# A change to a kernel

A Trainium2 kernel in raw Bass for eight cores. Each change is traced through the code before it is run; then its result is given, and at the end why.

## The inputs

The reference program's inputs, by name, type and shape, before any split over the cores:

~~~text
x: float32 [32, 512, 512]
cond_1024: float32 [32, 512]
mask_BxS_bk0: bool [32, 512]
L0_cond_ada_w: float32 [512, 1536]
L0_cond_ada_b: float32 [1536]
L0_cond_ssm_w1: float32 [512, 512]
L0_cond_ssm_b1: float32 [512]
L0_cond_ssm_w2: float32 [512, 512]
L0_cond_ssm_b2: float32 [512]
L0_cond_bwd_w1: float32 [512, 512]
L0_cond_bwd_b1: float32 [512]
L0_cond_bwd_w2: float32 [512, 512]
L0_cond_bwd_b2: float32 [512]
L0_cond_ffada_w: float32 [512, 1536]
L0_cond_ffada_b: float32 [1536]
L0_cond_ff_w1: float32 [512, 1024]
L0_cond_ff_b1: float32 [1024]
L0_cond_ff_w2: float32 [1024, 512]
L0_cond_ff_b2: float32 [512]
~~~

## The kernel

This version passes the check below. Parts that the changes do not touch are left out, as marked.

~~~python
from contextlib import ExitStack
import concourse.bass as bass
from concourse import mybir
F32 = mybir.dt.float32
BF16 = mybir.dt.bfloat16
F32R = mybir.dt.float32r
U32 = mybir.dt.uint32
I32 = mybir.dt.int32
ALU = mybir.AluOpType
ACT = mybir.ActivationFunctionType
AX = mybir.AxisListType
CORES = 8
P = 128
EPS = 1e-6
DMA = 16
CAP = 288
def build(nc, x, cond, mask, ada_w, ada_b, ssm_w1, ssm_b1, ssm_w2, ssm_b2, bwd_w1, bwd_b1, bwd_w2, bwd_b2,
          ffada_w, ffada_b, ff_w1, ff_b1, ff_w2, ff_b2, out):
    B, S, D = x.shape
    T = B * S
    C = T // P
    K = D // P
    J = 4
    W = J * P
    N = C // J
    LAST = N - 1
    PER = P // B
    HID = ff_w1.shape[1]
    M = HID // P
    HALF = M // 2
    G = 3
    SLOTS = G * P
    GROUP = [min(P, CAP - P * g) for g in range(G)]
    RING = 3
    NOT_MASKED = float(4 * T)
    TURN_AFTER = [2, 3, 4, 5]
    LATE_TURN_AFTER = [3, 4, 5, 6]
    GATE_AFTER, ADD_AFTER = [0, 2, 4, 5], [1, 3, 4, 6]
    assert HID == 2 * D and K == HALF == J and C == N * J and P % B == 0 and B * K == P and SLOTS - P < CAP <= SLOTS <= W
    ctx = ExitStack()
    with ctx:
        def sb(name, shape, dt=F32):
            return ctx.enter_context(nc.sbuf_tensor(name, shape, dt))
        def sem(name):
            return ctx.enter_context(nc.semaphore(name))
        w1_hi, w1_lo = sb("w1_hi", [P, K, HID], F32R), sb("w1_lo", [P, K, HID], F32R)
        w2_hi, w2_lo = sb("w2_hi", [P, M, D], F32R), sb("w2_lo", [P, M, D], F32R)
        with nc.sbuf_tensor("early", [P, 2 * K * D + P], F32) as first:
# ... lines 49 to 57 left out
        gate_b, gate_b2 = [table_b[:, i, :] for i in range(2)]
        scaleT, shiftT = sb("scaleT", [P, K, B]), sb("shiftT", [P, K, B])
        with nc.sbuf_tensor("finding", [P, 3 * W], F32) as finding, nc.sbuf_tensor("exact", [P, W], F32R) as exact:
            pass
# ... lines 62 to 71 left out
        upto, before, ones = halves[:, 0:P], halves[:, P:2 * P], halves[:, 2 * P:3 * P]
# ... lines 73 to 77 left out
        b1_b, b1_a = columns[:, 0:M], columns[:, M:2 * M]
        scale_col, shift_col = columns[:, 2 * M:2 * M + K], columns[:, 2 * M + K:2 * M + 2 * K]
        mask_u8 = sb("mask_u8", [P, C], mask.dtype)
        mask_bf, mask_f = sb("mask_bf", [P, C], BF16), sb("mask_f", [P, C])
# ... lines 82 to 93 left out
        ps_o = [ctx.enter_context(nc.psum_tensor(f"ps_o{j}", [P, 512], F32)) for j in range(J)]
        ps_h = [ctx.enter_context(nc.psum_tensor(f"ps_h{i}", [P, 512], F32)) for i in range(2)]
        ps_x = [ctx.enter_context(nc.psum_tensor(f"ps_x{i}", [P, 512], F32)) for i in range(2)]
        norm_d = nc.dram_tensor("norm_rows", [P * J, D], F32).ap()
        ssm_d = nc.dram_tensor("ssm_rows", [CAP, D], F32).ap()
        mid_d = nc.dram_tensor("mid_rows", [T, D], F32).ap()
# ... lines 100 to 116 left out
        silu_done, cond_turned, siluT_ready, columns_turned, columns_ready = (
            sem("silu_done"), sem("cond_turned"), sem("siluT_ready"), sem("columns_turned"), sem("columns_ready"))
        first_done, kept, mods_done, tables_ready, gate_b2_ready, b2_summed = (
            sem("first_done"), sem("kept"), sem("mods_done"), sem("tables_ready"), sem("gate_b2_ready"),
            sem("b2_summed"))
        w1_hi_ready, w1_lo_ready, w2_hi_ready, w2_lo_ready = (
# ... lines 123 to 133 left out
        so_copied, so_turned = sem("so_copied"), sem("so_turned")
        pick_ready, spread_ready, parts_done, parts_ready = (
            sem("pick_ready"), sem("spread_ready"), sem("parts_done"), sem("parts_ready"))
        class Pipe:
            def __init__(self, tag):
# ... lines 139 to 156 left out
        block = ctx.enter_context(nc.Block())
        last_halves = [(ps_o[J - 1][:, 0:D // 2], slice(0, D // 2)), (ps_x[0][:, 0:D // 2], slice(D // 2, D))]
        def wait_alone(eng, semaphore, value):
            eng.wait_ge(semaphore, value)
            eng.sem_inc(waited, 1)
        def x_tile(t):
            return x_sb[:, J * (t % 2):J * (t % 2) + J, :]
        def outside(eng):
            eng.wait_ge(counts_ready, 1)
            return eng.value_load(counts[0:1, 0:1], min_val=0, max_val=T * T)
        def to_all(vec):
            return vec.rearrange("(o d) -> o d", o=1).to_broadcast([P, vec.shape[0]])
        def to_rows(vec):
            return vec.rearrange("(o d) -> o d", o=1).to_broadcast([B, vec.shape[0]])
        def third(w, c):
            return w.rearrange("(k p) (c n) -> c p k n", p=P, c=3)[c]
        def w1_cut(w, m):
            return w[:, :, P * m:P * m + P]
        def raw_w1(m):
            return raw[:, m // HALF, :, P * (m % HALF):P * (m % HALF) + P]
        def raw_w2(m):
            return raw[:, 2 + m // HALF, m % HALF, :]
        def ring_w1(ring, i):
            return ring[:, i % RING, :].rearrange("p (k n) -> p k n", k=K)
        def ring_raw(i):
            part = [3, 0, 1, 2][i // HALF]
            if i < M:
                return raw[:, part, :, P * (i % HALF):P * (i % HALF) + P]
            return raw[:, part, i % HALF, :]
        xa, xc, over, ssm_rows = raw[:, 2, :, :], raw[:, 2, 0:G, :], raw[:, 3, :, :], raw[:, 0, 0:G, :]
        thirds = [x_tile(1), xhat[:, :, :], raw[:, 0, :, :], raw[:, 1, :, :]]
        tables = [gate_b, scale_a, shift_a, gate_a]
        third_banks = [ps_o[0], ps_o[1], ps_x[0], ps_x[1]]
        @block.sync
        def _(sp):
# ... lines 192 to 199 left out
            def w1_columns(w):
                return w.rearrange("(k p) n -> p k n", p=P)
            def w2_rows(w):
                return w.rearrange("(m p) n -> p m n", p=P)
# ... lines 204 to 209 left out
            def load_x(t):
                sp.dma_start(x_tile(t), x_cols[:, J * t:J * t + J, :]).then_inc(x_in[t - 1], DMA)
# ... lines 212 to 215 left out
            def load_third(i, w, c):
                sp.dma_start(thirds[i], third(w, c)).then_inc(third_in[i], DMA)
# ... lines 218 to 240 left out
            def store_out(t):
                sp.wait_ge(b.out_ready, J * t + J)
                sp.dma_start(out_cols[:, J * t:J * t + J, :], x_tile(t)).then_inc(out_stored[t], DMA)
# ... lines 244 to 262 left out
            def all_stored():
                sp.wait_ge(out_stored[2], DMA)
                sp.wait_ge(out_stored[LAST], DMA * (J - 1 + len(last_halves)))
# ... lines 266 to 290 left out
            def count_up(to, pattern, base, per_partition):
                nc.gpsimd.iota(to, pattern=pattern, base=base, channel_multiplier=per_partition,
                               allow_small_or_imprecise_dtypes=True).then_inc(consts_set, 1)
# ... lines 294 to 304 left out
            def power(pipe, t):
                for i, (first, end) in enumerate(((0, J - 1), (J - 1, J))):
                    pool.wait_ge(pipe.var_ready, 2 * t + i + 1)
                    nc.gpsimd.tensor_tensor(out=rstd[:, first:end], in0=var_eps[:, first:end],
                                            in1=minus_half[:, first:end], op=ALU.pow).then_inc(pipe.rstd_ready, 1)
# ... lines 310 to 353 left out
        def _(act):
# ... lines 355 to 363 left out
            def load_table(func):
                act.wait_ge(consts_set, 1)
                nc.scalar.activation(spare[:, :], minus_half[:, 0:1], func)
            def cut(to, of):
                return nc.scalar.activation(to, of, ACT.Copy)
            def cut_w1(m):
                cut(w1_cut(w1_hi, m), raw_w1(m)).then_inc(w1_hi_ready, 1)
            def cut_w2(m):
                act.wait_ge(w2_in[m // HALF], DMA)
                cut(w2_hi[:, m, :], raw_w2(m)).then_inc(w2_hi_ready, 1)
            def cut_input(pipe, ready, t, banks=(0, 1, 0, 1), of=ps_x, width=W, chunks=range(K)):
                for k in chunks:
                    act.wait_ge(ready, K * t + k + 1)
                    cut(y_hi[:, k, 0:width], of[banks[k]][:, 0:width]).then_inc(pipe.y_hi_ready, 1)
            def cut_hidden(pipe, s, b1, func, width=W, between=lambda m: None):
                for m in range(M):
                    act.wait_ge(pipe.h_summed, M * s + m + 1)
                    if m >= 2:
                        act.wait_ge(pipe.h_lo_ready, M * s + m - 1)
                    summed = ps_h[m % 2][:, 0:width]
                    nc.scalar.activation(whole[:, m % 2, 0:width], summed, func, bias=b1[:, m:m + 1])
                    nc.scalar.activation(h_hi[:, m, 0:width], summed, func, bias=b1[:, m:m + 1]
                                         ).then_inc(pipe.h_hi_ready, 1)
                    between(m)
            load_table(ACT.Gelu_apprx_tanh)
            for i in range(2):
                act.wait_ge(parts_done, i + 1)
                for part in (slice(0, D // 2), slice(D // 2, D)):
                    cut(whole[:, i, part], ps_x[i][:, part]).then_inc(parts_ready, 1)
            act.wait_ge(w1_in[0], DMA)
            cut_w1(0)
# ... lines 395 to 401 left out
            def cut_weights(m):
                for i in (2 * m, 2 * m + 1):
                    if i < HALF:
                        act.wait_ge(w1_in[2], DMA)
                        cut_w1(HALF + i)
                    elif i < HALF + M:
                        cut_w2(i - HALF)
# ... lines 409 to 419 left out
            def cut_ring(i):
                act.wait_ge(ssm_in[i // HALF], DMA)
                if i < RING:
                    act.wait_ge(tok_ready, 1)
                elif i - RING < M:
                    act.wait_ge(a.h_summed, i - RING + 1)
                else:
                    act.wait_ge(ring_used, i - RING - M + 1)
                to = ring_w1(ring_hi, i) if i < M else ring_hi[:, i % RING, :]
                cut(to, ring_raw(i)).then_inc(ring_hi_ready, 1)
            for i in range(RING):
                cut_ring(i)
            cut_input(a, a.x_turned, 0, (0, 1, 0, 1), ps_x, CAP)
            cut_hidden(a, 0, b1_a, ACT.Gelu, CAP, lambda m: cut_ring(m + RING))
            load_table(ACT.Gelu_apprx_tanh)
# ... lines 435 to 437 left out
            for k in range(K):
                act.wait_ge(b.shifted, K * 2 + k + 1)
                cut(y_hi[:, k, :], ps_x[k % 2][:, :]).then_inc(b.y_hi_ready, 1)
                if k < M - RING - 3:
                    cut_ring(M + RING + 3 + k)
            act.wait_ge(a.o_summed, 1)
            for f in range(K // 2):
                cut(xhat[:, f, 0:CAP], ps_o[f][:, 0:CAP]).then_inc(so_copied, 1)
            for t in (2, 3):
                cut_hidden(b, t, b1_b, ACT.Gelu_apprx_tanh)
                if t < LAST:
                    cut_input(b, b.shifted, t + 1)
            masked = outside(act)
            with act.If(masked > CAP):
                act.wait_ge(again, 1)
                for r in range(2):
                    act.wait_ge(again_raw, DMA * 4 * (r + 1))
                    if r:
                        act.wait_ge(again_stored, DMA * N)
                    for m in range(M):
                        cut(w1_cut(w1_hi, m), raw_w1(m)).then_inc(again_hi, 1)
                    for m in range(M):
                        cut(w2_hi[:, m, :], raw_w2(m)).then_inc(again_hi, 1)
                    for t in range(N):
                        if r:
                            cut_input(g_, g_.shifted, t)
                        else:
                            cut_input(g_, g_.x_turned, t)
                        cut_hidden(g_, N * r + t, (b1_a, b1_b)[r], (ACT.Gelu, ACT.Gelu_apprx_tanh)[r])
                act.wait_ge(again_stored, DMA)
        @block.vector
        def _(dve):
            steps = [0]
            def link(ins):
                steps[0] += 1
                ins.then_inc(dve_step, 1)
                dve.wait_ge(dve_step, steps[0])
            nc.vector.memset(one[:, :], 1.0)
            nc.vector.memset(ones, 1.0)
            def measure(pipe, t, tokens, arrived=None):
                def variance(first, end):
                    dve.wait_ge(pipe.mean_done, J * t + end)
                    nc.vector.tensor_scalar(var_eps[:, first:end], mean_var[:, first:end, 1], EPS, None, ALU.add
                                            ).then_inc(pipe.var_ready, 1)
                for j in range(J + 1):
                    if j < J:
                        if arrived:
                            dve.wait_ge(arrived[j], DMA)
                        nc.vector.bn_stats(stats[:, j, :], tokens[:, j, :]).then_inc(pipe.stats_done, 1)
                    if j:
                        dve.wait_ge(pipe.stats_done, J * t + j)
                        nc.vector.bn_aggr(mean_var[:, j - 1, :], stats[:, j - 1, :]).then_inc(pipe.mean_done, 1)
                    if j == J - 1:
                        variance(0, j)
                    if j == J:
                        variance(j - 1, j)
            def scale(pipe, t, tokens, to, by, columns=range(J)):
                dve.wait_ge(pipe.mean_done, J * t + J)
                for j in columns:
                    nc.vector.scalar_tensor_tensor(out=to[:, j, :], in0=tokens[:, j, :], scalar=mean_var[:, j, 0:1],
                                                   in1=by, op0=ALU.subtract, op1=ALU.mult).then_inc(pipe.scaled, 1)
            def normal(pipe, t, to, plus):
                for j in range(J):
                    dve.wait_ge(pipe.rstd_ready, 2 * t + 1 + (j == J - 1))
                    dve.wait_ge(pipe.scaled, J * t + j + 1)
                    nc.vector.scalar_tensor_tensor(out=to[:, j, :], in0=to[:, j, :], scalar=rstd[:, j:j + 1],
                                                   in1=plus, op0=ALU.mult, op1=ALU.add).then_inc(pipe.xhat_ready, 1)
            def centre(pipe, t, tokens):
                dve.wait_ge(pipe.mean_done, J * t + J)
                for j in range(J):
                    dve.wait_ge(pipe.rstd_ready, 2 * t + 1 + (j == J - 1))
                    nc.vector.tensor_scalar(xhat[:, j, :], tokens[:, j, :], mean_var[:, j, 0:1], rstd[:, j:j + 1],
                                            ALU.subtract, ALU.mult).then_inc(pipe.xhat_ready, 1)
            def by_token(bank):
                return bank[:, :].rearrange("p (j b q) -> p j b q", j=J, b=B)
            def to_tokens(table):
                return table.rearrange("p (o b u) -> p o b u", o=1, u=1).to_broadcast([P, J, B, PER])
            def modulate(pipe, t, k, bank, by):
                dve.wait_ge(pipe.x_turned, K * t + k + 1)
                nc.vector.tensor_tensor(by_token(bank), by_token(bank), to_tokens(by), ALU.mult).then_inc(pipe.scaled, 1)
            def add_shift(pipe, t, k, bank, plus):
                dve.wait_ge(pipe.scaled, K * t + k + 1)
                nc.vector.tensor_tensor(by_token(bank), by_token(bank), to_tokens(plus), ALU.add).then_inc(pipe.shifted, 1)
            def chunk_input(pipe, t, k, between=lambda: None):
                modulate(pipe, t, k, ps_x[k % 2], scaleT[:, k, :])
                between()
                add_shift(pipe, t, k, ps_x[k % 2], shiftT[:, k, :])
            def low_input(pipe, t, banks=(0, 1, 0, 1), of=ps_x, width=W, chunks=range(K)):
                for k in chunks:
                    dve.wait_ge(pipe.y_hi_ready, K * t + k + 1)
                    nc.vector.tensor_tensor(y_lo[:, k, 0:width], of[banks[k]][:, 0:width],
                                            y_hi[:, k, 0:width].bitcast(F32), ALU.subtract
                                            ).then_inc(pipe.y_lo_ready, 1)
            def low_hidden(pipe, s, between=lambda m: None, width=W):
                for m in range(M):
                    dve.wait_ge(pipe.h_hi_ready, M * s + m + 1)
                    nc.vector.tensor_tensor(h_lo[:, m, 0:width], whole[:, m % 2, 0:width],
                                            h_hi[:, m, 0:width].bitcast(F32), ALU.subtract
                                            ).then_inc(pipe.h_lo_ready, 1)
                    between(m)
            def find_1():
                dve.wait_ge(mask_in, DMA)
                dve.wait_ge(consts_set, 5)
                nc.vector.tensor_copy(mask_bf[:, :], mask_u8[:, :]).then_inc(mask_ready, 1)
                link(nc.vector.tensor_copy(mask_f[:, :], mask_u8[:, :]))
                nc.vector.tensor_scalar(unmasked[:, :], mask_f[:, C - J:C], -NOT_MASKED, NOT_MASKED, ALU.mult, ALU.add)
                nc.vector.tensor_scalar(upto, diff, 0.0, None, ALU.is_ge).then_inc(mask_ready, 1)
                nc.vector.tensor_scalar(before, diff, 0.0, None, ALU.is_gt).then_inc(mask_ready, 1)
                with nc.allow_low_precision("counts up to 16 are exact"):
                    nc.vector.tensor_reduce(tallies[:, 0:1], mask_f[:, 0:C - J], AX.X, ALU.add)
                    nc.vector.tensor_reduce(tallies[:, 1:2], mask_f[:, C - J:C], AX.X, ALU.add).then_inc(mask_ready, 1)
            def find_2():
                dve.wait_ge(totals_ps, 1)
                nc.vector.tensor_copy(totals[:, :], ps_h[1][0:J, 0:P]).then_inc(totals_ready, 1)
                link(nc.vector.tensor_copy(col_total[:, :], ps_h[1][0:J, 0:1]))
                nc.vector.tensor_copy(last_count[:, :], ps_h[1][0:1, P + 1:P + 2])
                link(nc.vector.tensor_copy(other_count[:, :], ps_h[1][0:1, P:P + 1]))
                nc.vector.scalar_tensor_tensor(out=counts[0:1, 0:1], in0=other_count[:, :], scalar=float(T),
                                               in1=last_count[:, :], op0=ALU.mult, op1=ALU.add
                                               ).then_inc(counts_ready, 1)
            def find_3():
                dve.wait_ge(ranks_ps, 1)
                nc.vector.tensor_copy(finder[:, 0:P - 1], ps_h[1][0:J, 2 * P:3 * P - 1])
                link(nc.vector.tensor_copy(edges[:, 1:2], ps_h[1][0:J, 3 * P - 1:3 * P]))
                nc.vector.tensor_copy(finder[:, P - 1:P], col_no[:, :])
                nc.vector.tensor_tensor(edges[:, 0:1], edges[:, 1:2], col_total[:, :], ALU.subtract)
                link(nc.vector.tensor_scalar(in_col, slot_no, edges[:, 1:2], None, ALU.is_lt))
                nc.vector.scalar_tensor_tensor(out=col_hot, in0=slot_no, scalar=edges[:, 0:1], in1=in_col,
                                               op0=ALU.is_ge, op1=ALU.mult).then_inc(col_hot_ready, 1)
                nc.vector.tensor_tensor(over_no[:, :], ps_h[1][:, 3 * P:3 * P + J], unmasked[:, :], ALU.add
                                        ).then_inc(over_ready, 1)
            def find_4():
                dve.wait_ge(found_ps, 1)
                found = ps_x[0][:, 0:SLOTS].rearrange("p (g i) -> p g i", g=G)
                slots = slot_of[:, :].rearrange("p (g o) -> p g o", o=1)
                link(nc.vector.tensor_tensor(upto_slot, found[:, :, 0:P - 1], slots.to_broadcast([P, G, P - 1]),
                                             ALU.is_le))
                link(nc.vector.tensor_reduce(place[:, :], upto_slot, AX.X, ALU.add))
                nc.vector.scalar_tensor_tensor(out=tok_no[:, :], in0=place[:, :], scalar=float(J),
                                               in1=found[:, :, P - 1], op0=ALU.mult, op1=ALU.add
                                               ).then_inc(tok_ready, 1)
            find_1()
            dve.wait_ge(cond_turned, 1)
            nc.vector.tensor_copy(siluT[:, :, :], ps_h[0][:, 0:K * B].rearrange("p (k b) -> p k b", k=K)
                                  ).then_inc(siluT_ready, 1)
            find_2()
            dve.wait_ge(ident_ready, 1)
            for k in range(K):
                rows = slice(B * k, B * k + B)
                nc.vector.tensor_copy(pick[rows, :], ident[rows, rows]).then_inc(pick_ready, 1)
            measure(b, 0, x_tile(0), [x0_in[j // 2] for j in range(J)])
            centre(b, 0, x_tile(0))
            dve.wait_ge(columns_turned, 1)
            nc.vector.tensor_copy(columns[:, :], ps_h[0][:, 0:2 * M + 2 * K]).then_inc(columns_ready, 1)
            dve.wait_ge(columns_ready, 1)
            nc.vector.tensor_scalar(scale_col, scale_col, 1.0, None, ALU.add).then_inc(columns_ready, 1)
            find_3()
            def add_parts(i, bank, rows):
                nc.vector.tensor_tensor(whole[:, i % 2, :], bank[:, :], rows, ALU.add).then_inc(parts_ready, 1)
            def keep(i, table, bank, bias, first, end):
                dve.wait_ge(first_done, i + 1)
                bias = bias[:, first:end].rearrange("p (k o) -> p k o", o=1).to_broadcast([P, end - first, B])
                nc.vector.tensor_tensor(table[:, first:end, :], bias,
                                        bank[:, B * first:B * end].rearrange("p (k b) -> p k b", b=B), ALU.add
                                        ).then_inc(kept, 1)
                dve.wait_ge(kept, i + 1)
            dve.wait_ge(columns_ready, 2)
            keep(0, scaleT, ps_x[0], scale_col, 0, K)
            for k in range(K - 1):
                modulate(b, 0, k, ps_o[k], scaleT[:, k, :])
            keep(1, shiftT, ps_h[1], shift_col, 0, 1)
            add_shift(b, 0, 0, ps_o[0], shiftT[:, 0, :])
            keep(2, shiftT, ps_x[1], shift_col, 1, K)
            add_shift(b, 0, 1, ps_o[1], shiftT[:, 1, :])
            modulate(b, 0, K - 1, ps_o[K - 1], scaleT[:, K - 1, :])
            for k in range(2, K):
                add_shift(b, 0, k, ps_o[k], shiftT[:, k, :])
            low_input(b, 0, range(K), ps_o)
            def between_0(m):
                if m == 1:
                    find_4()
                if m == 2:
                    for k in range(K):
                        rows = slice(B * k, B * k + B)
                        nc.vector.tensor_copy(
                            spread[rows, :].rearrange("p (b q) -> p b q", q=PER),
                            ident[rows, rows].rearrange("p (b o) -> p b o", o=1).to_broadcast([B, B, PER])
                        ).then_inc(spread_ready, 1)
            def based(t):
                nc.vector.tensor_tensor(x_tile(t), x_tile(t), table_b[:, 1:2, :].to_broadcast([P, J, D]), ALU.add
                                        ).then_inc(b.biased, 1)
            def gate_sub(t, j, summed, part=slice(0, D)):
                nc.vector.tensor_tensor(summed, summed, gate_b[:, part], ALU.mult).then_inc(b.gated, 1)
            def add_sub(t, j, summed, part=slice(0, D), more=0):
                dve.wait_ge(b.gated, J * t + j + 1 + more)
                to = x_tile(t)[:, j, part]
                nc.vector.tensor_tensor(to, summed, to, ALU.add).then_inc(b.out_ready, 1)
            def gate_tile(t):
                dve.wait_ge(b.biased, t + 1)
                dve.wait_ge(b.o_summed, t + 1)
                for j in range(J):
                    gate_sub(t, j, ps_o[j][:, :])
                for j in range(J):
                    add_sub(t, j, ps_o[j][:, :])
            low_hidden(b, 0, between_0)
            dve.wait_ge(rows_in, 4 * DMA)
            dve.wait_ge(b.h_lo_ready, M)
            for i in range(4):
                dve.wait_ge(parts_done, 3 + i)
                if i >= 2:
                    dve.wait_ge(mods_done, i - 1)
                add_parts(i, third_banks[i], tables[i])
            dve.wait_ge(x_in[0], DMA)
            measure(b, 1, x_tile(1))
            centre(b, 1, x_tile(1))
            dve.wait_ge(xa_in, DMA)
            measure(a, 0, xa)
            dve.wait_ge(tables_ready, 4)
            chunk_input(b, 1, 0)
            scale(a, 0, xa, xa, scale_a, (0, 1))
            low_input(b, 1, chunks=(0,))
            chunk_input(b, 1, 1)
            scale(a, 0, xa, xa, scale_a, (2, 3))
            low_input(b, 1, chunks=(1,))
            dve.wait_ge(ff_b2_in, DMA)
            nc.vector.tensor_tensor(gate_b2, gate_b2, gate_b, ALU.mult).then_inc(gate_b2_ready, 1)
            chunk_input(b, 1, 2)
            dve.wait_ge(gate_b2_ready, 1)
            based(0)
            low_input(b, 1, chunks=(2,))
            chunk_input(b, 1, 3)
            low_input(b, 1, chunks=(3,))
            normal(a, 0, xa, shift_a)
            dve.wait_ge(b.biased, 1)
            dve.wait_ge(b.o_summed, 1)
            def between_1(m):
                if m == 0:
                    gate_sub(0, 0, ps_o[0][:, :])
                    gate_sub(0, 1, ps_o[1][:, :])
                    add_sub(0, 0, ps_o[0][:, :])
                if m == 1:
                    add_sub(0, 1, ps_o[1][:, :])
                    gate_sub(0, 2, ps_o[2][:, :])
                    gate_sub(0, 3, ps_o[3][:, :])
                if m == 2:
                    add_sub(0, 2, ps_o[2][:, :])
                    add_sub(0, 3, ps_o[3][:, :])
            low_hidden(b, 1, between_1)
            based(1)
            dve.wait_ge(x_in[1], DMA)
            measure(b, 2, x_tile(2))
            centre(b, 2, x_tile(2))
            low_input(a, 0, (0, 1, 0, 1), ps_x, CAP)
            dve.wait_ge(b.biased, 2)
            dve.wait_ge(b.o_summed, 2)
            def between_a(m):
                if m in GATE_AFTER:
                    gate_sub(1, GATE_AFTER.index(m), ps_o[GATE_AFTER.index(m)][:, :])
                if m in ADD_AFTER:
                    add_sub(1, ADD_AFTER.index(m), ps_o[ADD_AFTER.index(m)][:, :])
            low_hidden(a, 0, between_a, CAP)
            for k in range(K):
                chunk_input(b, 2, k)
                low_input(b, 2, chunks=(k,))
            dve.wait_ge(a.o_summed, 1)
            for f in range(K // 2, K):
                nc.vector.tensor_copy(xhat[:, f, 0:CAP], ps_o[f][:, 0:CAP]).then_inc(so_copied, 1)
            def ssm_row(g):
                n = GROUP[g]
                dve.wait_ge(so_turned, g + 1)
                nc.vector.tensor_tensor(ssm_rows[0:n, g, :], ps_o[g][0:n, :], b2_a[0:n, :], ALU.add
                                        ).then_inc(a.out_ready, 1)
            def gate_over(j):
                dve.wait_ge(over_in[j], DMA)
                nc.vector.tensor_tensor(over[:, j, :], over[:, j, :], gate_a, ALU.mult).then_inc(over_gated, 1)
            def add_over(j):
                dve.wait_ge(over_gated, j + 1)
                to = x_tile(3)[:, j, :]
                nc.vector.tensor_tensor(to, to, over[:, j, :], ALU.add).then_inc(x3_fixed, 1)
            def between_2(m):
                if m == 0:
                    dve.wait_ge(b2_summed, 1)
                    for g in range(G):
                        ssm_row(g)
                if m == 4:
                    dve.wait_ge(x_in[2], DMA)
                    gate_over(0)
                    gate_over(1)
                if m == 5:
                    add_over(0)
                    add_over(1)
                    gate_over(2)
                if m == 6:
                    gate_over(3)
                    add_over(2)
                    add_over(3)
                if m == 7:
                    dve.wait_ge(x3_fixed, J)
                    measure(b, 3, x_tile(3))
            low_hidden(b, 2, between_2)
            centre(b, 3, x_tile(3))
            based(2)
            for k in range(K):
                chunk_input(b, 3, k)
                low_input(b, 3, chunks=(k,))
            gate_tile(2)
            low_hidden(b, 3)
            based(3)
            dve.wait_ge(b.biased, N)
            for j in range(J - 1):
                dve.wait_ge(b.o_summed, N + j)
                gate_sub(LAST, j, ps_o[j][:, :])
                add_sub(LAST, j, ps_o[j][:, :])
            for i, (bank, part) in enumerate(last_halves):
                dve.wait_ge(b.o_summed, N + J - 1 + i)
                gate_sub(LAST, J - 1, bank, part)
                add_sub(LAST, J - 1, bank, part, i)
            masked = outside(dve)
            with dve.If(masked > CAP):
                dve.wait_ge(again, 1)
                for r in range(2):
                    for m in range(M):
                        dve.wait_ge(again_hi, 2 * M * r + m + 1)
                        nc.vector.tensor_tensor(w1_cut(w1_lo, m), raw_w1(m), w1_cut(w1_hi, m).bitcast(F32),
                                                ALU.subtract).then_inc(again_lo, 1)
                    for m in range(M):
                        dve.wait_ge(again_hi, 2 * M * r + M + m + 1)
                        nc.vector.tensor_tensor(w2_lo[:, m, :], raw_w2(m), w2_hi[:, m, :].bitcast(F32),
                                                ALU.subtract).then_inc(again_lo, 1)
                    for t in range(N):
                        s = N * r + t
                        tokens = x_tile(0)
                        dve.wait_ge(again_in, DMA * (s + 1))
                        measure(g_, s, tokens)
                        if r:
                            centre(g_, s, tokens)
                        else:
                            scale(g_, s, tokens, xhat, scale_a)
                            normal(g_, s, xhat, shift_a)
                        for k in range(K):
                            if r:
                                chunk_input(g_, s, k)
                            low_input(g_, s, chunks=(k,))
                        low_hidden(g_, s)
                        dve.wait_ge(g_.o_summed, s + 1)
                        for j in range(J):
                            if r:
                                nc.vector.tensor_tensor(ps_o[j][:, :], ps_o[j][:, :], gate_b, ALU.mult
                                                        ).then_inc(g_.biased, 1)
                                dve.wait_ge(g_.biased, J * s + j + 1)
                                nc.vector.tensor_tensor(ps_o[j][:, :], ps_o[j][:, :], gate_b2, ALU.add
                                                        ).then_inc(g_.gated, 1)
                                dve.wait_ge(g_.gated, J * s + j + 1)
                                nc.vector.tensor_tensor(tokens[:, j, :], ps_o[j][:, :], tokens[:, j, :], ALU.add
                                                        ).then_inc(g_.out_ready, 1)
                            else:
                                nc.vector.tensor_tensor(ps_o[j][:, :], ps_o[j][:, :], b2_a, ALU.add
                                                        ).then_inc(g_.biased, 1)
                                dve.wait_ge(g_.biased, J * s + j + 1)
                                nc.vector.tensor_tensor(ps_o[j][:, :], ps_o[j][:, :], gate_a, ALU.mult
                                                        ).then_inc(g_.gated, 1)
                                dve.wait_ge(g_.gated, J * s + j + 1)
                                nc.vector.scalar_tensor_tensor(
                                    out=tokens[:, j, :], in0=ps_o[j][:, :], scalar=mask_f[:, J * t + j:J * t + j + 1],
                                    in1=tokens[:, j, :], op0=ALU.mult, op1=ALU.add).then_inc(g_.out_ready, 1)
                dve.wait_ge(again_in, DMA)
        @block.tensor
        def _(pe):
            def idle_matmuls(n):
                for _ in range(n):
                    nc.tensor.matmul(ps_h[0][:, 0:P], ident, ident, start=True, stop=True)
            pe.wait_ge(ident_ready, 1)
            idle_matmuls(4)
            pe.wait_ge(silu_done, 1)
            for k in range(K):
                last = nc.tensor.transpose(ps_h[0][:, B * k:B * k + B], silu_sb[:, P * k:P * k + P], ident[0:B, 0:B])
            last.then_inc(cond_turned, 1)
            column = mask_bf[:, C - J:C]
            pe.wait_ge(mask_ready, 4)
            nc.tensor.matmul(ps_h[1][:, P:P + 2], ones, tallies[:, :], start=True, stop=True)
            nc.tensor.matmul(ps_h[1][0:J, 0:P], column, ones, start=True, stop=True).then_inc(totals_ps, 1)
            pe.wait_ge(siluT_ready, 1)
            pe.wait_ge(counts_ready, 1)
            nc.tensor.matmul(ps_h[1][0:J, 2 * P:3 * P], column, upto, start=True, stop=False)
            nc.tensor.matmul(ps_h[1][0:J, 2 * P:3 * P], before[0:J, 0:J], totals[:, :], start=False, stop=True)
            nc.tensor.matmul(ps_h[1][:, 3 * P:3 * P + J], before, column, start=True, stop=False)
            nc.tensor.matmul(ps_h[1][:, 3 * P:3 * P + J], totals[:, :], before[0:J, 0:J], start=False, stop=True
                             ).then_inc(ranks_ps, 1)
            idle_matmuls(10)
            def strips(to, of, arrived, meanwhile=0):
                for k in range(K):
                    if k == K // 2:
                        idle_matmuls(meanwhile)
                    if k % 2 == 0:
                        pe.wait_ge(arrived[k // 2], DMA)
                    last = nc.tensor.matmul(to[B * k:B * k + B, :], siluT[:, k, :], of[:, k, :], start=True, stop=True,
                                            tile_position=(0, B * k))
                last.then_inc(parts_done, 1)
            def spread_parts(i, to, part=slice(0, D)):
                return nc.tensor.matmul(to, spread[:, :], whole[:, i % 2, part], start=True, stop=True)
            def pick_parts(i, to, k):
                return nc.tensor.matmul(to[:, B * k:B * k + B], whole[:, i, P * k:P * k + P], pick[:, :],
                                        start=True, stop=True)
            def turn_first(k):
                for j in range(J):
                    last = nc.tensor.transpose(ps_o[k][:, P * j:P * j + P], xhat[:, j, P * k:P * k + P], ident)
                last.then_inc(b.x_turned, 1)
            strips(ps_x[0], early[:, 0, :, :], early_in[0:2], 3)
            pe.wait_ge(b.xhat_ready, J)
            turn_first(0)
            pe.wait_ge(columns_in, 5 * DMA)
            nc.tensor.transpose(ps_h[0][:, 0:2 * M + 2 * K], biases, ident[0:2 * M + 2 * K, 0:2 * M + 2 * K]
                                ).then_inc(columns_turned, 1)
            pe.wait_ge(pick_ready, K)
            for k in range(K):
                pe.wait_ge(parts_ready, 2)
                last = pick_parts(0, ps_x[0], k)
            last.then_inc(first_done, 1)
            turn_first(1)
            strips(ps_x[1], early[:, 1, :, :], early_in[2:4])
            turn_first(2)
            pe.wait_ge(over_ready, 1)
            pe.wait_ge(parts_ready, 3)
            pick_parts(1, ps_h[1], 0).then_inc(first_done, 1)
            pe.wait_ge(parts_ready, 4)
            for k in range(1, K):
                last = pick_parts(1, ps_x[1], k)
            last.then_inc(first_done, 1)
            turn_first(3)
            pe.wait_ge(columns_ready, 1)
            idle_matmuls(1)
            def turn_chunk(pipe, t, k):
                if k == 0:
                    pe.wait_ge(pipe.xhat_ready, J * t + J)
                if k >= 2:
                    pe.wait_ge(pipe.y_lo_ready, K * t + k - 1)
                for j in range(J):
                    last = nc.tensor.transpose(ps_x[k % 2][:, P * j:P * j + P], xhat[:, j, P * k:P * k + P], ident)
                last.then_inc(pipe.x_turned, 1)
            def turn_slots(k):
                if k >= 2:
                    pe.wait_ge(a.y_lo_ready, k - 1)
                for g in range(G):
                    n = GROUP[g]
                    if k == 0:
                        pe.wait_ge(xc_in[g], DMA)
                    last = nc.tensor.transpose(ps_x[k % 2][:, P * g:P * g + n], xc[0:n, g, P * k:P * k + P],
                                               ident[0:n, 0:n])
                last.then_inc(a.x_turned, 1)
            def layer1(pipe, s, between=lambda m: None):
                for m in range(M):
                    if m >= 2:
                        pe.wait_ge(pipe.h_hi_ready, M * s + m - 1)
                    if pipe is b and s == 0:
                        pe.wait_ge(w1_lo_ready, m + 1)
                        if m == 1:
                            pe.wait_ge(kept, 3)
                    to, part = ps_h[m % 2][:, :], slice(P * m, P * m + P)
                    for k in range(K):
                        if m == 0:
                            pe.wait_ge(pipe.y_hi_ready, K * s + k + 1)
                        nc.tensor.matmul(to, w1_hi[:, k, part], y_hi[:, k, :], start=(k == 0), stop=False)
                        nc.tensor.matmul(to, w1_lo[:, k, part], y_hi[:, k, :], start=False, stop=False)
                    for k in range(K):
                        if m == 0:
                            pe.wait_ge(pipe.y_lo_ready, K * s + k + 1)
                        last = nc.tensor.matmul(to, w1_hi[:, k, part], y_lo[:, k, :], start=False, stop=(k == K - 1))
                    last.then_inc(pipe.h_summed, 1)
                    between(m)
            def add_products(j, m, to, part=slice(0, D)):
                hi, lo = h_hi[:, m, P * j:P * j + P], h_lo[:, m, P * j:P * j + P]
                nc.tensor.matmul(to, hi, w2_hi[:, m, part], start=(m == 0), stop=False)
                nc.tensor.matmul(to, hi, w2_lo[:, m, part], start=False, stop=False)
                return nc.tensor.matmul(to, lo, w2_hi[:, m, part], start=False, stop=(m == M - 1))
            def layer2(pipe, s, turn, turn_after=TURN_AFTER):
                for m in range(M):
                    if pipe is b and s == 0:
                        pe.wait_ge(w2_lo_ready, m + 1)
                    pe.wait_ge(pipe.h_lo_ready, M * s + m + 1)
                    for j in range(J):
                        last = add_products(j, m, ps_o[j][:, :])
                    if m == M - 1:
                        last.then_inc(pipe.o_summed, 1)
                    if m in turn_after:
                        turn(turn_after.index(m))
            def find_slots(m):
                if m == 1:
                    pe.wait_ge(col_hot_ready, 1)
                    for g in range(G):
                        last = nc.tensor.matmul(ps_x[0][:, P * g:P * g + P], col_hot[:, P * g:P * g + P], finder,
                                                start=True, stop=True)
                    last.then_inc(found_ps, 1)
            layer1(b, 0, find_slots)
            def later_strips(i):
                strips(third_banks[i], thirds[i], (third_in[i], third_in[i]))
            def later_table(i):
                if i == 0:
                    pe.wait_ge(spread_ready, K)
                pe.wait_ge(parts_ready, 5 + i)
                spread_parts(i, third_banks[i][:, :]).then_inc(mods_done, 1)
            later_strips(0)
            later_strips(1)
            pe.wait_ge(tok_ready, 1)
            later_strips(2)
            later_table(0)
            later_strips(3)
            later_table(1)
            later_table(2)
            later_table(3)
            pe.wait_ge(tables_ready, 2)
            def turn_after_tables(k):
                if k == 0:
                    pe.wait_ge(tables_ready, 4)
                turn_chunk(b, 1, k)
            layer2(b, 0, turn_after_tables, LATE_TURN_AFTER)
            layer1(b, 1)
            pe.wait_ge(b.out_ready, J)
            layer2(b, 1, turn_slots)
            for m in range(M):
                if m >= 2:
                    pe.wait_ge(a.h_hi_ready, m - 1)
                pe.wait_ge(ring_lo_ready, m + 1)
                cut_hi, cut_lo = ring_w1(ring_hi, m), ring_w1(ring_lo, m)
                for k in range(K):
                    if m == 0:
                        pe.wait_ge(a.y_lo_ready, k + 1)
                    to, hi, lo = ps_h[m % 2][:, 0:CAP], y_hi[:, k, 0:CAP], y_lo[:, k, 0:CAP]
                    nc.tensor.matmul(to, cut_hi[:, k, :], hi, start=(k == 0), stop=False)
                    nc.tensor.matmul(to, cut_hi[:, k, :], lo, start=False, stop=False)
                    last = nc.tensor.matmul(to, cut_lo[:, k, :], hi, start=False, stop=(k == K - 1))
                last.then_inc(a.h_summed, 1)
            pe.wait_ge(b.out_ready, J + G)
            for m in range(M):
                pe.wait_ge(ring_lo_ready, M + m + 1)
                pe.wait_ge(a.h_lo_ready, m + 1)
                cut_hi, cut_lo = ring_hi[:, (M + m) % RING, :], ring_lo[:, (M + m) % RING, :]
                for f in range(K):
                    if m == 0 and f == K - 1:
                        pe.wait_ge(b.out_ready, 2 * J)
                    part = slice(P * f, P * f + P)
                    hi, lo, to = h_hi[:, m, 0:CAP], h_lo[:, m, 0:CAP], ps_o[f][:, 0:CAP]
                    nc.tensor.matmul(to, cut_hi[:, part], hi, start=(m == 0), stop=False)
                    nc.tensor.matmul(to, cut_hi[:, part], lo, start=False, stop=False)
                    last = nc.tensor.matmul(to, cut_lo[:, part], hi, start=False, stop=(m == M - 1))
                last.then_inc(a.o_summed if m == M - 1 else ring_used, 1)
                if m in TURN_AFTER:
                    turn_chunk(b, 2, TURN_AFTER.index(m))
            def turn_ssm(m):
                if m == 0:
                    pe.wait_ge(so_copied, K)
                    for g in range(G):
                        n = GROUP[g]
                        for f in range(K):
                            last = nc.tensor.transpose(ps_o[g][0:n, P * f:P * f + P], xhat[:, f, P * g:P * g + n],
                                                       ident)
                        last.then_inc(so_turned, 1)
            layer1(b, 2, turn_ssm)
            pe.wait_ge(a.out_ready, G)
            layer2(b, 2, lambda k: turn_chunk(b, 3, k), LATE_TURN_AFTER)
            layer1(b, 3)
            pe.wait_ge(b.out_ready, J * LAST)
            for j in range(J - 1):
                for m in range(M):
                    if j == 0:
                        pe.wait_ge(b.h_lo_ready, M * LAST + m + 1)
                    last = add_products(j, m, ps_o[j][:, :])
                last.then_inc(b.o_summed, 1)
            for bank, part in last_halves:
                for m in range(M):
                    last = add_products(J - 1, m, bank, part)
                last.then_inc(b.o_summed, 1)
            masked = outside(pe)
            with pe.If(masked > CAP):
                pe.wait_ge(again, 1)
                for s in range(2 * N):
                    for k in range(K):
                        turn_chunk(g_, s, k)
                    pe.wait_ge(again_lo, 2 * M * (s // N + 1))
                    layer1(g_, s)
                    if s:
                        pe.wait_ge(g_.out_ready, J * s)
                    layer2(g_, s, lambda k: None)
                pe.wait_ge(again_lo, 2 * M)
WEIGHTS = ['L0_cond_ada_w', 'L0_cond_ada_b', 'L0_cond_ssm_w1', 'L0_cond_ssm_b1', 'L0_cond_ssm_w2', 'L0_cond_ssm_b2',
           'L0_cond_bwd_w1', 'L0_cond_bwd_b1', 'L0_cond_bwd_w2', 'L0_cond_bwd_b2', 'L0_cond_ffada_w',
           'L0_cond_ffada_b', 'L0_cond_ff_w1', 'L0_cond_ff_b1', 'L0_cond_ff_w2', 'L0_cond_ff_b2']
def kernel(**inputs):
    import numpy as np
    import concourse.bacc as bacc
# ... lines 1027 to 1032 left out
    def share(array, core):
        return np.ascontiguousarray(np.stack([array[b, (core + b) % CORES::CORES][order] for b in range(rows)]))
# ... lines 1035 to 1037 left out
    args = [nc.dram_tensor(f"in_{name}", maps[0][name].shape, mybir.dt.from_np(maps[0][name].dtype),
                           kind="ExternalInput").ap() for name in ['x', 'cond_1024', 'mask'] + WEIGHTS]
    args.append(nc.dram_tensor("out_0", (rows, length // CORES, features), F32, kind="ExternalOutput").ap())
# ... lines 1041 to 1044 left out
    for core in range(CORES):
# ... lines 1046 to 1049 left out
~~~

## The check

Each version is built for the chip and then run in the instruction-level simulator with its race detector on. The run must end, and the outputs must be finite and agree with the reference within bounds. A version can fail by a data race, a semaphore race, a deadlock, NaN or inf, wrong values, a read of memory that it has not written, or a refusal by the build. The simulator fills memory that was never written with NaN and refuses most reads of bytes that still belong to an earlier tile. The race detector takes semaphore waits and drains, with what follows from them, as order. Queue order serves between TensorE's matmuls and transposes, except in the row-tile case below; on another engine it does not order a compute instruction's write after an earlier compute instruction's read, whatever the distance. It also counts as data races, when nothing orders them, two engines on one PSUM bank and 32-partition quadrant, reads included; two matmuls from different row tiles of one tiling mode into one bank and quadrant; and two Pool instructions in which different Q7 cores both read or both write the same 16 partitions, the cores being counted from each operand's start partition. A wait on an engine's compute instruction covers its earlier compute instructions. Most reads of SBUF or PSUM bytes last written under another tensor's name are refused, padding included.

## Change 1, to the kernel above

~~~diff
--- before.py
+++ after.py
@@ -850,7 +850,7 @@
                                 ).then_inc(columns_turned, 1)
             pe.wait_ge(pick_ready, K)
             for k in range(K):
-                pe.wait_ge(parts_ready, 2)
+                pe.wait_ge(parts_ready, 1 + k // 2)
                 last = pick_parts(0, ps_x[0], k)
             last.then_inc(first_done, 1)
             turn_first(1)
@@ -859,8 +859,8 @@
             pe.wait_ge(over_ready, 1)
             pe.wait_ge(parts_ready, 3)
             pick_parts(1, ps_h[1], 0).then_inc(first_done, 1)
-            pe.wait_ge(parts_ready, 4)
             for k in range(1, K):
+                pe.wait_ge(parts_ready, 3 + k // 2)
                 last = pick_parts(1, ps_x[1], k)
             last.then_inc(first_done, 1)
             turn_first(3)
~~~

### Trace

1. Hunks, in order.
 - Hunk 1, TensorE, first pick loop: the wait before `pick_parts(0, ps_x[0], k)` goes from `parts_ready` 2 to `1 + k // 2`. Touched: `whole[:, 0, ...]`, `pick`, bank `ps_x[0]`.
 - Hunk 2, TensorE, second pick loop: the single `pe.wait_ge(parts_ready, 4)` is removed, and each trip k = 1..3 waits for `3 + k // 2`. Touched: `whole[:, 1, ...]`, `pick`, bank `ps_x[1]`.

2. Sizes. `B * K == P` and `K == HALF == J` with J = 4 give K = 4, B = 32, M = 8, D = 512. Each `ps_x` tensor is [128, 512] F32, which is 2 KiB per partition, one whole bank.

3. Who increments `parts_ready`. ScalarE runs, for i = 0 and 1, `act.wait_ge(parts_done, i + 1)` and then two cuts: `cut(whole[:, i, part], ps_x[i][:, part]).then_inc(parts_ready, 1)`, with parts 0:256 and 256:512. Value 1 means the first half of `ps_x[0]` is copied, 2 the second half, 3 the first half of `ps_x[1]`, 4 the second. VectorE's `add_parts` adds later ones, after `dve.wait_ge(parts_done, 3 + i)`. TensorE reaches those counts only in `later_strips`, long after these loops. Can a VectorE increment therefore meet the new waits? It cannot; the counts are unambiguous.

4. Waits by hand. Loop 1: k = 0, 1, 2, 3 wait for 1, 1, 2, 2. Loop 2: k = 1, 2, 3 wait for 3, 4, 4, after the standing wait for 3 before k = 0.

5. Is the data read by each matmul ready? `pick_parts(i, to, k)` reads `whole[:, i, P * k:P * k + P]`. For k = 0 and 1 the columns are 0:128 and 128:256, both inside the half covered by count 1 (or 3). For k = 2 and 3 they are 256:384 and 384:512, covered by count 2 (or 4). The SBUF read-after-write is ordered in every trip. `pick` is covered by `pe.wait_ge(pick_ready, K)`.

6. Is the output bank free? In loop 1, k = 0 writes `ps_x[0][:, 0:32]` and k = 1 writes `ps_x[0][:, 32:64]`. The stationary operand has 128 columns, so all 128 partitions, hence all four quadrants, are written. At `parts_ready` = 1 ScalarE's second cut, reading `ps_x[0][:, 256:512]` on all partitions, may be about to start or be in progress. The bytes are disjoint, but the bank and quadrants are the same. The Trainium skill's PSUM page says that a TensorE write and a ScalarE read on one bank and quadrant collide even at disjoint columns, and that guarding must be by bank.

7. Does something else order the second cut before trip k = 0? Between the strips and the loop TensorE waits for `b.xhat_ready` J, `columns_in` and `pick_ready` K.
 - `pick_ready` comes from VectorE after `find_2` and `ident_ready`; neither printed chain waits for `parts_ready`.
 - `b.xhat_ready` comes from `centre`, which waits for `mean_done` and `rstd_ready`; the printed `power` waits only for `var_ready`.
 - `columns_in` counts DMAs whose issuing lines are left out. The two cuts are printed back to back with nothing between them, so a DMA issued by ScalarE before them carries no order after the second. One issued after the cuts would need a wait on their completion to carry it, and none is shown.
 - ScalarE's queue order alone is no help to TensorE here.
 The former wait for 2 was the ordering of this write after that read, and it is gone for k = 0 and 1.

8. Loop 2. k = 0 goes to `ps_h[1]`, a bank that these ScalarE cuts do not read, and its wait is unchanged. k = 1 now waits for 3 and writes `ps_x[1][:, 32:64]`, while the fourth cut may be reading `ps_x[1][:, 256:512]`. Between the standing wait for 3 and this trip there is only the k = 0 matmul and no wait on anything ScalarE does afterwards. It is the same conflict a second time.

9. Values and progress. Bytes written before the second cut ends lie in columns 0:64 and the cut reads 256:512, so modelled values would be unchanged. `start=True` clears only written-bits of the bank, and no accumulation is open there. All waits are lower than or equal to the earlier ones, so no new deadlock can appear.

10. Weighing. The earliest fault is TensorE's write of `ps_x[0]` at k = 0 against ScalarE's second-half read of the same bank, unordered on every schedule as far as the printed lines show. The `ps_x[1]` case follows. Both are PSUM bank conflicts, so a data race is the forecast, with no semaphore race, hang or wrong value ahead of it.

Verdict before the run: it fails with a data race (chance of passing: 4 in 100).

### Result

The version failed with a data race.

~~~text
PsumBankConflict: PSUM bank conflict (core 0): PE WRITE(ps_x0) and the earlier Activation READ(ps_x0) both use PSUM bank 6, partitions 0-31, and nothing orders them: the earlier instruction is Activation instruction #10 and engine PE is only synchronized with Activation instructions through #9.
Prior Instruction I-376 : ACT Activation out=[dt.float32@whole_set+256:[[1024, 128], [1, 256]]] in=[dt.float32@ps_x0_set+256:[[512, 128], [1, 256]], 0, 1, 0] func=ActivationFunctionType.Copy  update:S[parts_ready]++1
Current Instruction I-2309 :  PE Matmult wait:S[parts_ready]>=1 out=[dt.float32@ps_x0_set:[[512, 128], [1, 32]]] in=[dt.float32@pick_set:[[32, 128], [1, 32]], dt.float32@whole_set:[[1024, 128], [1, 128]]] start_tensor_calc=True stop_tensor_calc=True tile_size=(128, 128) tile_position=(0, 0) 
~~~

## Trying a fix

Steps 6 and 7 found this fault: PE's k = 0 pick, waiting for `parts_ready` 1, writes `ps_x0`, bank 6, while Activation #10 (I-376) may be reading columns from 256; PE is synchronized only through #9. Step 8 names the twin in `ps_x[1]`. Early picks need banks ScalarE is not reading.

~~~diff
--- before.py
+++ after.py
@@ -603,10 +603,10 @@
                 dve.wait_ge(kept, i + 1)
             dve.wait_ge(columns_ready, 2)
-            keep(0, scaleT, ps_x[0], scale_col, 0, K)
+            keep(0, scaleT, ps_o[K - 1], scale_col, 0, K)
             for k in range(K - 1):
                 modulate(b, 0, k, ps_o[k], scaleT[:, k, :])
-            keep(1, shiftT, ps_h[1], shift_col, 0, 1)
+            keep(1, shiftT, ps_h[1], shift_col, 0, K // 2)
             add_shift(b, 0, 0, ps_o[0], shiftT[:, 0, :])
-            keep(2, shiftT, ps_x[1], shift_col, 1, K)
+            keep(2, shiftT, ps_x[1], shift_col, K // 2, K)
             add_shift(b, 0, 1, ps_o[1], shiftT[:, 1, :])
             modulate(b, 0, K - 1, ps_o[K - 1], scaleT[:, K - 1, :])
@@ -852,5 +852,5 @@
             for k in range(K):
                 pe.wait_ge(parts_ready, 1 + k // 2)
-                last = pick_parts(0, ps_x[0], k)
+                last = pick_parts(0, ps_o[K - 1], k)
             last.then_inc(first_done, 1)
             turn_first(1)
@@ -859,9 +859,12 @@
             pe.wait_ge(over_ready, 1)
             pe.wait_ge(parts_ready, 3)
-            pick_parts(1, ps_h[1], 0).then_inc(first_done, 1)
-            for k in range(1, K):
+            for k in range(K // 2):
+                last = pick_parts(1, ps_h[1], k)
+            last.then_inc(first_done, 1)
+            for k in range(K // 2, K):
                 pe.wait_ge(parts_ready, 3 + k // 2)
                 last = pick_parts(1, ps_x[1], k)
             last.then_inc(first_done, 1)
+            pe.wait_ge(kept, 1)
             turn_first(3)
             pe.wait_ge(columns_ready, 1)
~~~

`ps_o[3]` is idle until `turn_first(3)`, which now waits for `kept` 1, after `keep(0)` has read it. That wait needs only `first_done` 1 and earlier TensorE work, so it cannot form a cycle. Shift chunks 0 and 1 share `ps_h[1]`, free after `over_ready`; chunks 2 and 3 use `ps_x[1]` after count 4. The three `keep` ranges still cover every chunk. The main remaining risk is an unseen use of `ps_o[3]` in a left-out line. Chance of passing: 91 in 100.

The patched version passed the check.

The run confirms that the patched version is free of both bank conflicts in the simulator; it was not run on a chip. The patch cures the fault and keeps all lowered counts, giving up only that the second `first_done` now follows two picks and `turn_first(3)` gains a wait. "needs only `first_done` 1 and earlier TensorE work" is false: `keep(0)` also stands behind `x0_in` and Pool's `rstd_ready`, both already covered by `turn_first(0)`'s wait.

## Why change 1 failed

The rule stands in the message and in the Trainium skill on PSUM: two engines on one bank and quadrant need an order, whatever the columns. Before the change, the waits for `parts_ready` 2 and 4 placed ScalarE's last read of each bank ahead of the first pick into it. A chip would be harmed if the two overlap: the skill measured a collision error and mostly wrong data for the reader.

The trace in hindsight. The forecast was right, by the real cause. Step 6 decided it, with step 7 ruling out another order; both hold. Step 3 holds as to `parts_done`, which TensorE raises to 3 and beyond only in `later_strips`; it waits for the later `parts_ready` counts in `later_table`. Step 9 confined "modelled values would be unchanged" to the model; on a chip the colliding read can return wrong data. Step 7 leaned on left-out lines for `columns_in` and said so; the message settles that doubt. Step 8's second conflict, `ps_x[1]` at k = 1 behind a wait for 3, follows from the same rule, but the failing run stopped before it. The patched version does not have it, because k = 1 now goes to `ps_h[1]` and `ps_x[1]` is first picked into at k = 2, behind a wait for 4.

To carry over. When a wait on a producer that reads a PSUM bank piece by piece is lowered to match the piece consumed, check also whether the consumer writes that same bank in a 32-partition quadrant that the producer reads: the write needs the producer's last read of that bank and quadrant finished, even at disjoint columns.
